# A change to a kernel

A Trainium2 kernel in raw Bass. Each change is traced through the code before it is run; then its result is given, and at the end why.

## The inputs

From the reference program:

~~~python
kernel_name = 'mk_seq_postln_d1_jaxref_r8_41ce86'
_drawn_inputs = setup_inputs
def setup_inputs(seed: int=0):
    np.random.seed(seed)
    _w = jnp.asarray
    def _L0_attn_setup():
        import jax, jax.numpy as jnp
        import numpy as np
        HEADS = 16
        DIM_HEAD = 64
        B, T, C = (4, 256, 128)
        def apply_rope(x):
            d = x.shape[-1]
            seq_len = x.shape[1]
            inv_freq = 1.0 / 10000.0 ** (jnp.arange(0, d, 2, dtype=jnp.float32) / d)
            pos = jnp.arange(seq_len, dtype=jnp.float32)
            ang = pos[:, None] * inv_freq[None, :]
            sin = jnp.sin(ang)[None]
            cos = jnp.cos(ang)[None]
            x1, x2 = (x[..., 0::2], x[..., 1::2])
            rot = jnp.stack([x1 * cos - x2 * sin, x1 * sin + x2 * cos], axis=-1)
            return rot.reshape(x.shape)
        key = jax.random.key(seed)
        ks = jax.random.split(key, 6)
        inner = HEADS * DIM_HEAD
        w = 0.02
        return {'x': jax.random.normal(ks[0], (B, T, C), dtype=jnp.float32), 'Wq': jax.random.normal(ks[1], (C, inner), dtype=jnp.float32) * w, 'Wk': jax.random.normal(ks[2], (C, inner), dtype=jnp.float32) * w, 'Wv': jax.random.normal(ks[3], (C, inner), dtype=jnp.float32) * w, 'Wo': jax.random.normal(ks[4], (inner, C), dtype=jnp.float32) * w, 'bo': jnp.zeros((C,), dtype=jnp.float32)}
    _L0_attn_in = _L0_attn_setup()
    def _L0_ffn_setup():
        import jax, jax.numpy as jnp
        import numpy as np
        B, S, H, E, K, I = (4, 256, 128, 8, 2, 512)
        GATE_EPS = 1e-06
        LN_EPS = 1e-05
        key = jax.random.key(seed)
        k0, k1, k2, k3 = jax.random.split(key, 4)
        x = jax.random.normal(k0, (B, S, H), jnp.float32)
        gate_w = jax.random.normal(k1, (E, H), jnp.float32) * np.float32(np.sqrt(2.0 / (H + E)))
        expert_bias = jnp.zeros((E,), jnp.float32)
        w_up = jax.random.normal(k2, (E, I, H), jnp.float32) * np.float32(np.sqrt(2.0 / (H + I)))
        w_down = jax.random.normal(k3, (E, H, I), jnp.float32) * np.float32(np.sqrt(2.0 / (H + I)))
        return {'x': x, 'gate_w': gate_w, 'expert_bias': expert_bias, 'w_up': w_up, 'w_down': w_down}
    _L0_ffn_in = _L0_ffn_setup()
    _d = {'L0_attn_x': _L0_attn_in['x'], 'L0_attn_Wq': _L0_attn_in['Wq'], 'L0_attn_Wk': _L0_attn_in['Wk'], 'L0_attn_Wv': _L0_attn_in['Wv'], 'L0_attn_Wo': _L0_attn_in['Wo'], 'L0_attn_bo': _L0_attn_in['bo'], 'L0_ffn_gate_w': _L0_ffn_in['gate_w'], 'L0_ffn_expert_bias': _L0_ffn_in['expert_bias'], 'L0_ffn_w_up': _L0_ffn_in['w_up'], 'L0_ffn_w_down': _L0_ffn_in['w_down']}
    _x0 = _d['L0_attn_x']
    _d['L0_attn_x'] = jax.random.normal(jax.random.fold_in(jax.random.key(seed), 1), (8, 512, 128), dtype=_x0.dtype)
    del _x0
    return _d
def setup_inputs(seed=0):
    import zlib
    import numpy as np
    out = dict(_drawn_inputs(seed))
    spreads = {'L0_attn_bo': (0.0, 0.1), 'L0_ffn_expert_bias': (0.0, 0.1)}
    factors = {'L0_attn_Wq': 8.0, 'L0_attn_Wk': 8.0}
    for name, (base, spread) in spreads.items():
        noise = np.random.default_rng([zlib.crc32(name.encode()), seed]).standard_normal(out[name].shape)
        drawn = base * np.exp(spread * noise) if base else spread * noise
        out[name] = jnp.asarray(drawn.astype(out[name].dtype))
    for name, factor in factors.items():
        out[name] = (out[name] * factor).astype(out[name].dtype)
    return out
~~~

## The kernel

This version passes the check below. Parts that the changes do not touch are left out, as marked.

~~~python
import concourse.bass as bass
from concourse import mybir
from contextlib import ExitStack
from itertools import accumulate
F32 = mybir.dt.float32
F32R = mybir.dt.float32r
ALU = mybir.AluOpType
ACT = mybir.ActivationFunctionType
AX = mybir.AxisListType
P = 128
B, T, C = 8, 512, 128
D = 64
HEADS = 16
PAIRS = HEADS // 2
E, I = 8, 512
# ... lines 16 to 18 left out
UNITS = B * PAIRS
# ... lines 20 to 24 left out
PLAIN = 2
SWAPPED = 2 * 16
# ... lines 27 to 32 left out
def tiles_begun(batches):
    return (batches * T * K + E * (P - 1)) // P
TILES = tiles_begun(B)
TABLE = TILES + -TILES % 4
REGION = B * T + P
SPARE = E * REGION
Y0 = 2 * E * P
SPARES = SPARE + (E - 1) * P
XT, GROUP = 20, 4
HEAD, FRONT = B // 4, B // 2
KNOWN = B - 2
EARLY = (FRONT * T * K - E * (P - 1)) // P
EARLY -= EARLY % GROUP
PARTS = ((0, QB // 2), (QB // 2, QB))
CLASSES = B - FRONT + 1 + len(PARTS)
AB_SEGMENTS, LATE_SEGMENTS = 2 * E, CLASSES * E
COMPLETE = [EARLY + E] * HEAD + [tiles_begun(max(FRONT, b + 1)) for b in range(HEAD, B - 1)]
PART_COMPLETE = [TILES - (QB - end) * K for first, end in PARTS]
DIRECT = 3
FIRST_DIRECT, LAST_ROWS = TILES - DIRECT, (PARTS[-1][1] - PARTS[-1][0]) * P
LAST_ROW = Y0 + (B * T - LAST_ROWS) * K
assert FIRST_DIRECT >= PART_COMPLETE[-2]
BIG = 2.0 ** 20
ROW = C + 2
LN_EPS = 1e-5
SEED, LOGITS_READ, SHIFTED, CHOSEN, RANKS_READ, SLOTS, ROUTE = 5, 6, 8, 19, 24, 32, 32
HIGH_AT, SPLIT_AT = 1, 4
STATS_AT, NORM_AT, TURN_AT, LOGITS_AT, PICK_AT, CHOOSE_AT, RANK_AT, PLACE_AT = 1, 2, 3, 4, 5, 6, 7, 0
HEAD_AT, FRONT_AT = (HEAD + 1) * PAIRS, (FRONT + 1) * PAIRS
# ... lines 62 to 68 stand in the diff
STEPS_AT, STEPS_SET = 12, 4 + 2 * CLASSES + 1
COUNTED_HEAD, COUNTED_FRONT, COUNTED_EARLY, COUNTED_REST, COUNTED_NEXT = 8, 20, 31, 45, (52, 59)
I32 = mybir.dt.int32
BF16 = mybir.dt.bfloat16
LAST_TURN, LAST_LOGITS, LAST_EXP, LAST_RANK, LAST_TABLE, LAST_SENDS = 3, 4, 5, 7, 11, 7
LAST_COPY, LAST_PADS = 11, {21: (0, 1, 2, 3), 22: (4, 5), 23: (6, 7)}
LOAD_AT = {51: (0, 1), 58: (2, 3), 66: (4,)}
SUM_AT = {42: 0, 43: 1, 50: 2, 52: 3, 58: 4, 61: 5, 69: 6}
ADD_AT = {47: 0, 49: 1, 55: 2, 57: 3, 64: 4, 66: 5}
ROOTS_AT = {45: 0, 53: 1, 62: 2}
REFINE_AT = {46: 0, 54: 1, 63: 2}
FACTORS_AT = {54: (0, HEAD), 63: (HEAD, FRONT)}
MEET_AT, CLEAR_AT = 58, 20
NORM2_AT = {58 + i: (i // QB, i % QB, i % QB + 1) for i in range(HEAD * QB)}
NORM2_AT.update({67 + i: (HEAD, i, i + 1) for i in range(QB // 2)})
POOL_NORMS, LAST_NORMS = (0, 0, 0, 1, 1, 1, 0, 0), QB - PARTS[1][0]
AHEAD, XLEAD, W_LOADS = GROUP, 4, 18
# ... lines 86 to 91 stand in the diff
SPACE = 448
WARM = 9
GATE_EPS = 1e-6
ROOT_SEED = float(0x5F3759DF)
NEWTON, STEPS = 3, 4
NEG = -3.0e38
HUGE = 3.0e38
def build_block(nc, xT_h, x_h, wqk_h, wv_h, wo_h, bo_h, cos_h, sin_h, gate_h, ebias_h, wup_h, wdown_h, xrows, yrows, turns, out_h):
    ctx = ExitStack()
    with ctx:
        def sb(name, shape, dtype=F32):
            return ctx.enter_context(nc.sbuf_tensor(name, shape, dtype))
        def in_turn(first, then):
            with ExitStack() as attention_only:
                held = [attention_only.enter_context(nc.sbuf_tensor(*of)) for of in first]
            return held, sb(*then)
        def ps(name, shape=(P, 512)):
            return ctx.enter_context(nc.psum_tensor(name, list(shape), F32))
        def sem(name):
            return ctx.enter_context(nc.semaphore(name))
        ident = sb("ident", [P, P])
        causal = sb("causal", [P, T])
        cos_t = sb("cos_t", [P, T])
        sin_t = sb("sin_t", [P, T])
        bo_t = sb("bo_t", [P, C])
        gate_t = sb("gate_t", [P, E])
        ebias_t = sb("ebias_t", [P, E])
        order = sb("order", [P, E])
        before_t = sb("before_t", [P, P], BF16)
# ... lines 121 to 136 left out
        qT, kT = ([qk[i][:, which, :] for i in range(2)] for which in range(2))
        shared = sb("shared", [P, 3 * QB * VS * P + PAIRS * P])
# ... lines 139 to 142 left out
        q_cos, q_rot, k_rot, k_even = (turning[:, i, :] for i in range(4))
# ... lines 144 to 151 left out
        k_cos = [k_even, k_odd[:, :]]
# ... lines 153 to 193 left out
        xt += [t[:, i * ROW:i * ROW + ROW] for t in (cos_t, sin_t, qT[1], v_old) for i in range(3)]
        xT = [sb(f"xT{i}", [P, P]) for i in range(4)]
        w_tile = [sb(f"w_tile{i}", [P, I]) for i in range(2)] + [qT[0], kT[0]]
        hT = [sb(f"hT{i}", [P, I]) for i in range(2)] + [x_next]
        w_stage = [w_tile[0], w_tile[1], hT[0], hT[1]]
        ys = [sb(f"ys{i}", [P, C])[:, :] for i in range(4)] + [t[:, i * C:i * C + C] for t in (OT[0], OT[1], kT[1], v_old_more) for i in range(4)]
# ... lines 200 to 261 left out
        k_kept, swapped = sem("k_kept"), sem("swapped")
        q_ready, k_ready, v_ready = sem("q_ready"), sem("k_ready"), sem("v_ready")
        scored = sem("scored")
# ... lines 265 to 324 left out
        def last_batch(batch):
            return batch == B - 1
# ... lines 327 to 345 left out
        def prefix(engine, done, n, dst):
            src = 0
            for k in (1, 2, 4, 8, 16, 32):
                if k < n:
                    out = dst[:, 0:n + 1] if 2 * k >= n else sums[1 - src][:, ZERO:ZERO + n + 1]
                    done(engine.tensor_tensor(out, sums[src][:, ZERO:ZERO + n + 1], sums[src][:, ZERO - k:ZERO + n + 1 - k], ALU.add))
                    src = 1 - src
        @block.sync
        def _(sp):
            def attention_loads(u, p, n, batch, first, last):
                if first:
                    sp.dma_start(x_first[:, :], xT_h[:, 0:T]).then_inc(x0_in, 16)
                    sp.dma_start(cos_t[:, :], cos_h).then_inc(rope_in, 16)
                    sp.dma_start(w_stage[0][:, 2 * P:4 * P], wqk_h[:, 2 * P:4 * P]).then_inc(wqk_in[0], 16)
                    sp.dma_start(sin_t[:, :], sin_h).then_inc(rope_in, 16)
                    sp.dma_start(wv, wv_h).then_inc(wv_in, 16)
                    for i in range(1, PAIRS // 2):
                        sp.dma_start(w_stage[i][:, :], wqk_h[:, i * 4 * P:(i + 1) * 4 * P]).then_inc(wqk_in[i], 16)
                    for dst, src in ((bo_t, bo_h), (gate_t, gate_h), (ebias_t, ebias_h)):
                        sp.dma_start(dst[:, :], src).then_inc(consts_in, 16)
                if n == 0 and not last_batch(batch):
                    wait(sp, x_high, batch)
                    wait(sp, x_split, batch)
                    if batch == 1:
                        sp.wait_ge(v_proj, 3 * QB)
                    sp.dma_start(x_next[:, :], xT_h[:, bass.ds(batch * T + T, T)]).then_inc(x_next_in, 16)
                wait(sp, y_done, u - 1)
                sp.dma_start(wo[p][:, :], wo_h[bass.ds((u % PAIRS) * P, P), :]).then_inc(wo_in[p], 16)
                if first:
# ... lines 375 to 382 stand in the diff
                if n == TURN_AT and batch > 0:
                    copy_rows(batch - 1)
                if u == CLEAR_AT:
                    for i in range(LAST_ROWS * K // P):
                        sp.dma_start(yrows[LAST_ROW + i * P:LAST_ROW + i * P + P, :], pad_rows[:, 0:C]).then_inc(cleared, 16)
                if u in EARLY_PLACES_AT:
                    sp.wait_ge(tables_ready, 1)
                    load_places(*EARLY_PLACES_AT[u])
                if u in EARLY_NUMBERS_AT:
                    of = EARLY_NUMBERS_AT[u]
                    experts.extend(values(mybir.EngineType.SP, tile_expert, of[0], of[1] - of[0], E - 1))
                if not last:
                    store_turned(u, p)
                if first:
                    load_turned(u, p)
                if u + 2 < UNITS:
                    swap(u + 2, p)
                if not first and not last:
                    load_turned(u, p)
                if u in UP_AT:
                    sp.wait_ge(maxed, BLK * u + DONE_BY[0])
                    if 0 in UP_AT[u]:
                        sp.wait_ge(pv_done, UNITS - VS)
                    if 4 in UP_AT[u]:
                        sp.wait_ge(wv_split, 2)
                    if 6 in UP_AT[u]:
                        sp.wait_ge(q_ready, UNITS)
                    load_up(UP_AT[u][0])
                    sp.wait_ge(maxed, BLK * u + BLK)
                    for e in UP_AT[u][1:]:
                        load_up(e)
            rows, experts = [], []
            def store_turned(u, p):
                sp.wait_ge(turned, 2 * u + 2)
                wait(sp, turns_in, LOADED * (u - 1))
                sp.dma_start(turns[p * P:p * P + P, :], turned_pr[:, :, :, :].rearrange("p b c s -> p (b c s)")).then_inc(stored, 16)
            def load_turned(u, p):
                sp.wait_ge(stored, 16 * (u + 1))
                wait(sp, pv_done, u - 1)
                squares = turns[p * P:p * P + P, :].rearrange("(a r) (b n) -> b r a n", r=SQ, b=LANES)
                for b in range(LANES):
                    sp.dma_start(PT[p][SQ * b:SQ * b + SQ, LANES * (QB - 1):, :, :].rearrange("k a c s -> k a (c s)"),
                                 squares[b]).then_inc(turns_in, 16)
# ... lines 426 to 431 stand in the diff
            def load_places(first, end):
                rows.extend(values(mybir.EngineType.SP, tile_row, first, end - first, SPARES))
            def load_x(b):
                rows = x_h.rearrange("(t p) c -> p t c", p=P)
                sp.dma_start(x_acc[:, b * QB:b * QB + QB, :], rows[:, b * QB:b * QB + QB, :]).then_inc(x_in, 16)
            def load_up(e):
                sp.dma_start(wup[:, e * I:e * I + I], wup_h[:, e * I:e * I + I]).then_inc(w_in, 16)
            def copy_rows(b):
                sp.wait_ge(x1_ready, (QB + 1) * (b + 1))
                sp.dma_start(pay[b % 2][:, :, 1, 0:C], pay[b % 2][:, :, 0, 0:C]).then_inc(pay_copied, 16)
                sp.dma_start(x_acc[:, b * QB:b * QB + QB, :], pay[b % 2][:, :, 0, 0:C]).then_inc(x1_kept, 16)
            attention_units(attention_loads)
            for i in range(2):
                sp.wait_ge(rows_sent[i], 16 * QB * K * KNOWN // 2)
            sp.wait_ge(spare_sent, 16 * E)
            sp.wait_ge(tables_ready, 1)
            def load_y(b):
                for t in range(COMPLETE[b] - XT, COMPLETE[b]):
                    sp.wait_ge(ys_sent[t % XT], 16 * (t // XT + 1))
                y_v = yrows[Y0:Y0 + B * T * K, :].rearrange("(t p k) c -> p t (k c)", p=P, k=K)
                sp.dma_start(y_buf(b), y_v[:, QB * b:QB * b + QB, :]).then_inc(y_in[b], 16)
            def load_last(part):
                b, complete = B - 1, min(PART_COMPLETE[part], FIRST_DIRECT)
                for t in range(complete - XT, complete):
                    sp.wait_ge(ys_sent[t % XT], 16 * (t // XT + 1))
                y_v = yrows[Y0:Y0 + B * T * K, :].rearrange("(t p k) c -> p t (k c)", p=P, k=K)
                first, end = PARTS[part]
                sp.dma_start(y_buf(b)[:, first:end, :], y_v[:, QB * b + first:QB * b + end, :]).then_inc(y_last_in[part], 16)
            def send_pad(e):
# ... lines 461 to 468 left out
            def load_rows(t, s):
                if t == 8:
                    sp.wait_ge(scored, BLK * UNITS)
                    sp.wait_ge(k_ready, UNITS)
# ... lines 473 to 516 left out
            sp.dma_start(out_v[:, NT - QB:half, :], f_acc[:, NT - QB:half, :]).then_inc(out_sent, 16)
            sp.wait_ge(end_normed, 1)
            sp.dma_start(out_v[:, half:NT, :], f_acc[:, half:NT, :]).then_inc(out_sent, 16)
            sp.wait_ge(out_sent, 16 * (B + 1))
        @block.gpsimd
        def _(pool):
            nc.gpsimd.memset(ident[:, :], 0.0).then_inc(pool_set, 1)
            nc.gpsimd.memset(causal[:, :], 0.0).then_inc(pool_set, 1)
            nc.gpsimd.iota(order[:, :], pattern=[[-1, E]], base=E, channel_multiplier=0,
                           allow_small_or_imprecise_dtypes=True).then_inc(pool_set, 1)
            nc.gpsimd.memset(pad_rows[:, 0:C + 1], 0.0).then_inc(pad_set, 1)
            nc.gpsimd.iota(pad_rows[:, C + 1:ROW + 2 * E - 1].bitcast(I32), pattern=[[P, 2 * E]], base=0,
                           channel_multiplier=1).then_inc(pad_set, 1)
            nc.gpsimd.memset(before_t[:, :], 1.0).then_inc(pool_set, 1)
            nc.gpsimd.memset(ones_t[:, :], 1.0).then_inc(pool_set, 1)
            for dst, pattern, first, step in (
                    (row_id[:, :, :], [[K * P, NT], [1, K]], Y0, K),
                    (next_row, [[REGION, E]], 0, 0), (region[:, :], [[REGION, E]], 0, 0)):
                nc.gpsimd.iota(dst, pattern=pattern, base=first, channel_multiplier=step,
                               allow_small_or_imprecise_dtypes=True).then_inc(pool_set, 1)
            pool.wait_ge(pool_set, 8)
            nc.gpsimd.affine_select(out=before_t[:, :], in_=before_t[:, :], compare_op=ALU.is_gt, fill=0.0,
                                    base=0, pattern=[[1, P]], channel_multiplier=-1).then_inc(pool_set, 1)
            nc.gpsimd.affine_select(out=ident[:, :], in_=ident[:, :], compare_op=ALU.not_equal, fill=1.0,
                                    base=0, pattern=[[-1, P]], channel_multiplier=1).then_inc(pool_set, 1)
            nc.gpsimd.affine_select(out=causal[:, T - P:T], in_=causal[:, T - P:T], compare_op=ALU.is_ge, fill=NEG,
                                    base=0, pattern=[[-1, P]], channel_multiplier=1).then_inc(pool_set, 1)
            def rotate_q(u, p):
                pool.wait_ge(swapped, SWAPPED * (2 * u + 1 if u < PLAIN else u + PLAIN + 1))
# ... lines 546 to 551 stand in the diff
                pool.wait_ge(swapped, SWAPPED * (u + PLAIN + 1))
                nc.gpsimd.tensor_tensor(kT[p][:, :], k_cos[p], kT[p][:, :], ALU.add).then_inc(k_ready, 1)
            def split_weights(i):
                pool.wait_ge(wqk_in[i], 16)
                if i == 0:
                    pool.wait_ge(w0_in, 16)
                nc.gpsimd.tensor_copy(wqk[:, i, 0, :], w_stage[i][:, :]).then_inc(w_high, 1)
                pool.wait_ge(w_high, i + 1)
                nc.gpsimd.tensor_tensor(wqk[:, i, 1, :], w_stage[i][:, :], wqk[:, i, 0, :], ALU.subtract).then_inc(w_split, 1)
            def split_values(i):
                half = slice(i * VS * P, (i + 1) * VS * P)
                pool.wait_ge(wv_in, 16)
                nc.gpsimd.tensor_copy(wv_parts[:, 0, half], wv[:, half]).then_inc(wv_high, 1)
                pool.wait_ge(wv_high, i + 1)
                nc.gpsimd.tensor_tensor(wv_parts[:, 1, half], wv[:, half], wv_parts[:, 0, half], ALU.subtract).then_inc(wv_split, 1)
            def norm_tile(b, i):
                if i == 0:
                    pool.wait_ge(refined, NEWTON * STEPS * (b + 1))
                    wait(pool, rows_sent[b % 2], 16 * QB * K * (b // 2))
                nc.gpsimd.tensor_scalar(pay[b % 2][:, i, 0, 0:C], x_acc[:, b * QB + i, :], mv[:, i, 0:1], rstd[:, i:i + 1],
                                        ALU.subtract, ALU.mult).then_inc(x1_ready, 1)
            def name_rows(b):
                nc.gpsimd.tensor_copy(pay[b % 2][:, :, :, C + 1].bitcast(I32), row_id[:, b * QB:b * QB + QB, :]).then_inc(x1_ready, 1)
            def norm_half(b, half):
                for i in range(QB // 2 * half, QB // 2 * half + QB // 2):
                    norm_tile(b, i)
                if half == 1:
                    name_rows(b)
            def add_bias(b):
                pool.wait_ge(x_in, 16 * (b + 1))
                part = x_acc[:, b * QB:b * QB + QB, :]
                nc.gpsimd.tensor_tensor(part, part, bo_t[:, :].unsqueeze(1).to_broadcast([P, QB, C]), ALU.add).then_inc(x_set, 1)
# ... lines 584 to 641 left out
                done(nc.gpsimd.tensor_copy(lengths(0), head[:, :]))
                done(nc.gpsimd.tensor_tensor(lengths(1), full[:, :], head[:, :], ALU.subtract))
                prefix(nc.gpsimd, done, AB_SEGMENTS, starts_ab)
                done(nc.gpsimd.tensor_scalar(base[:, 1:AB_SEGMENTS + 1], starts_ab[:, 0:AB_SEGMENTS], float(-P), None, ALU.mult))
                done(nc.gpsimd.tensor_tensor(base[:, 1:E + 1], base[:, 1:E + 1], region[:, :], ALU.add))
                done(nc.gpsimd.tensor_scalar(part[:, :], head[:, :], float(P), None, ALU.mult))
                done(nc.gpsimd.tensor_tensor(part[:, :], part[:, :], region[:, :], ALU.add))
                done(nc.gpsimd.tensor_tensor(base[:, E + 1:2 * E + 1], base[:, E + 1:2 * E + 1], part[:, :], ALU.add))
            def first_rows(i, tiles_):
                rows = first_row[:, E * i:E * i + E]
                done(nc.gpsimd.tensor_scalar(rows, tiles_[:, :], float(P), None, ALU.mult))
                done(nc.gpsimd.tensor_tensor(rows, rows, region_late[:, :], ALU.add))
            def rest_front():
                done(nc.gpsimd.tensor_scalar(left[:, :], starts_ab[:, E:2 * E + 1], float(-EARLY), 0.0, ALU.add, ALU.max))
                done(nc.gpsimd.tensor_tensor(used[:, :], left[:, 1:E + 1], left[:, 0:E], ALU.subtract))
                done(nc.gpsimd.tensor_tensor(used[:, :], full[:, :], used[:, :], ALU.subtract))
                done(nc.gpsimd.tensor_tensor(later[:, :], used[:, :], begun[0][:, :], ALU.subtract))
                done(nc.gpsimd.tensor_scalar(later[:, :], later[:, :], 0.0, 0.0, ALU.add, ALU.max))
                done(nc.gpsimd.tensor_tensor(later[:, :], later[:, :], begun[0][:, :], ALU.add))
                done(nc.gpsimd.tensor_tensor(lengths(0), later[:, :], used[:, :], ALU.subtract))
                done(nc.gpsimd.tensor_tensor(lengths(1), begun[1][:, :], later[:, :], ALU.subtract))
                first_rows(0, used)
                first_rows(1, later)
                first_rows(2, begun[1])
            def count_next(i):
                pool.wait_ge(routed, ROUTE * (FRONT + i - 1))
                whole(begun[i], 1.0)
                done(nc.gpsimd.tensor_tensor(lengths(i), begun[i][:, :], begun[i - 1][:, :], ALU.subtract))
                first_rows(i + 1, begun[i])
# ... lines 671 to 676 stand in the diff
                    count_head()
                if u == FRONT_AT + 1:
                    count_front()
                if u == SUMS_AT:
                    sum_front()
                if u == REST_AT:
                    pool.wait_ge(steps_set, STEPS_SET)
                    rest_front()
                if u == NEXT_AT:
                    count_next(2)
                if u == NEXT_AT + PAIRS:
                    count_next(3)
                if batch > 1 and n == PLACE_AT + 1:
                    rows_ready(batch - 2)
                if batch > 1:
                    for choice in (SENDS_LAST if last_batch(batch) else SENDS).get(n, ()):
                        send_row(batch - 2, choice)
                if batch > 0 and n == NORM_AT:
                    refine_x1(batch - 1)
                if batch > 0 and n == NORM_AT + 1:
# ... lines 697 to 703 stand in the diff
                    turn_k(u + 2)
                if batch > 0 and n == NORM_AT:
                    norm_half(batch - 1, 0)
# ... lines 707 to 714 stand in the diff
                    pool.wait_ge(q_ready, u + 2)
                    split_weights(u - 1)
                if 2 + PAIRS // 2 <= u < 4 + PAIRS // 2:
                    split_values(u - 2 - PAIRS // 2)
            rotate_q(0, 0)
            rotate_q(1, 1)
            rotate_k(1, 1)
            attention_units(attention)
            pool.wait_ge(cleared, 16 * (LAST_ROWS * K // P))
            rows_ready(B - 2)
            u = UNITS - 1
            for choice, (step, count) in enumerate((
                    (maxed, BLK * u), (maxed, BLK * UNITS), (exped, BLK * UNITS), (pt_ready, 2 * UNITS), (pv_done, UNITS),
                    (y_done, UNITS), (y_read, 2 * UNITS), (xT_ready, 2))):
                pool.wait_ge(step, count)
                send_row(B - 2, choice)
            nc.gpsimd.iota(token_id, pattern=[[1, LAST_ROWS]], base=LAST_ROW // K, channel_multiplier=0,
                           allow_small_or_imprecise_dtypes=True).then_inc(tokens_set, 1)
            def send_y(t, s, first, last):
                if t >= FIRST_DIRECT:
                    return
                pool.wait_ge(y_ready, t + 1)
                pool.sem_inc(y_turn, 1)
                nc.gpsimd.indirect_dma_start(
                    out=yrows, out_offset=bass.IndirectOffsetOnAxis(ap=xt[s][:, C + 1:C + 2].bitcast(I32), axis=0),
                    in_=ys[s], in_offset=None).then_inc(ys_sent[s], 16)
                if t < FIRST_DIRECT - 3:
                    space()
                if t == LAST_SENDS:
# ... lines 744 to 761 left out
        def _(pe):
# ... lines 763 to 821 left out
            def score(u, p, group):
                for i, qb in enumerate(GROUPS[group]):
                    at = 3 * P * i
                    for h in range(2):
                        half = slice(D * h, D * h + D)
                        nc.tensor.matmul(SB[2 * (group % 2) + h][:, at:at + (qb + 1) * P], qT[p][half, qb * P:qb * P + P],
                                         kT[p][half, 0:(qb + 1) * P], start=True, stop=True).then_inc(scored, 1)
            def transpose(u, p, group):
                pe.wait_ge(exped, BLK * u + DONE_BY[group])
                if u == UNITS - 1 and group > 0:
                    pe.wait_ge(maxed, BLK * UNITS)
                elif group == 2:
                    pe.wait_ge(pt_ready, 2 * u + 1)
                else:
                    wait(pe, pt_ready, 2 * u)
                    pe.wait_ge(q_read, min(u + 3, UNITS))
                    if u == 0:
                        pe.wait_ge(k_read, 2)
                    if u == UNITS - 2:
                        pe.wait_ge(tables_ready, 1)
                to, at = turn_banks(u, group), 0
                for qb, blocks in turn_blocks(group):
                    for h, kb in blocks:
                        rows = Pr[ORDER.index((h, qb))][:, kb * P:kb * P + P]
                        last = nc.tensor.transpose(to[:, at:at + P], rows, ident[:, :])
                        at += P
                last.then_inc(transposed, 1)
            def attend(u, p):
                pe.wait_ge(v_ready, QB * (u // VS + 1))
                pe.wait_ge(turns_in, LOADED * (u + 1))
                if u < UNITS - 1:
                    pe.wait_ge(k_kept, min(u + 2, UNITS - PLAIN))
# ... lines 854 to 913 left out
            def attention(u, p, n, batch, first, last):
                if first:
                    warm_up()
                    project_q(0, 0, 0)
                    project_k(0, 0, 0)
                    project_q(1, 1, 0)
                    project_k(1, 1, 0)
                    for block in range(QB - 1):
                        if block == 2:
                            pe.wait_ge(q_read, 1)
                        project_v(block, v_bank(block))
                    pe.wait_ge(pool_set, POOL_SET)
                second = ((n + 2) % PAIRS, batch + 1 if n >= PAIRS - 2 else batch)
                pe.wait_ge(q_ready, u + 1)
                pe.wait_ge(k_ready, u + 1)
                wait(pe, maxed, BLK * u)
                score(u, p, 0)
                if u >= 2:
                    project_out(u - 2, p)
                elif first:
                    pe.wait_ge(q_read, 2)
                    project_v(QB - 1, v_bank(QB - 1))
                    pe.wait_ge(k_read, 1)
                    pe.wait_ge(v_ready, 1)
                if batch > 0 and n == TURN_AT + 1:
                    pe.wait_ge(x1T_ready, batch)
                if batch > 0 and n == LOGITS_AT + 1:
                    pe.wait_ge(routed, ROUTE * (batch - 1) + LOGITS_READ)
                if batch > 1 and n == 0:
# ... lines 943 to 952 stand in the diff
                if 1 <= u <= VBLOCKS - QB:
                    project_v(QB + u - 1)
                if not first:
                    transpose(u - 1, 1 - p, 2)
                if u + 2 < UNITS:
                    project_q(u + 2, *second)
                if batch > 0 and n == TURN_AT:
                    transpose_x1(batch - 1, u)
                if batch > 0 and n == LOGITS_AT:
                    logits(batch - 1, u)
                if batch > 0 and n == RANK_AT:
                    rank(batch - 1, u)
                if u == TABLE_AT:
                    turn_places(0, batch - 1, u)
                if not first:
                    attend(u - 1, 1 - p)
            def turn_places(n, b, u):
                pe.wait_ge(places_ready, n + 1)
                bank_free(b, u)
                nc.tensor.transpose(route_bank(b)[0:2, 0:P], places[:, :], ident[:, :]).then_inc(places_turned, 1)
            def transpose_x(t):
                pe.wait_ge(xt_in[t % XT], 16 * (t // XT + 1))
                nc.tensor.transpose(XB[t % 2], xt[t % XT][:, 0:C], ident[:, :]).then_inc(x_tr, 1)
            def up(t):
                if t < W_LOADS:
                    pe.wait_ge(w_tile_in[t % AHEAD], 16 * (t // AHEAD + 1))
                else:
                    pe.wait_ge(w_ready, t - W_LOADS + 1)
                pe.wait_ge(xT_ready, t + 1)
# ... lines 982 to 1061 left out
        def _(act):
# ... lines 1063 to 1082 left out
            def copy_pt(u, p, group):
                act.wait_ge(transposed, 2 * u + group + (1 if u == UNITS - 1 else 0))
                if group == 1:
                    wait(act, pv_done, u - 1)
                source, at = turn_banks(u, group), 0
                for qb, blocks in turn_blocks(group):
                    n = len(blocks) * P
                    last = nc.scalar.activation(pt_block_rows(p, qb), source[:, at:at + n].rearrange("k (c a s) -> k c a s", a=LANES, s=SQ), ACT.Copy)
                    at += n
                last.then_inc(pt_ready, 1)
            def keep_k(u):
                act.wait_ge(k_proj, u + 1)
                act.wait_ge(k_ready, u - 1)
                nc.scalar.activation(k_cos[u % 2], k_bank(u), ACT.Copy).then_inc(k_kept, 1)
            def copy_x1T(b):
                act.wait_ge(x1_tr, b + 1)
                nc.scalar.activation(x1T[:, :], route_bank(b), ACT.Copy).then_inc(x1T_ready, 1)
            def copy_o(u, p):
                act.wait_ge(pv_done, u + 1)
                wait(act, y_done, u - 1)
                nc.scalar.activation(OT[p][:, :], o_bank(u), ACT.Copy).then_inc(o_ready, 1)
            def exp_logits(b):
                act.wait_ge(routed, ROUTE * b + SHIFTED)
                nc.scalar.activation(wt[:, :, :], lg[:, :, :], ACT.Exp).then_inc(gate_exp, 1)
            def attention(u, p, n, batch, first, last):
                if first:
                    for block in range(QB):
                        copy_v(block, v_bank(block))
                if u >= 2:
                    copy_o(u - 2, p)
                if not first:
                    for j in range(FIRST_OF[2], BLK):
                        exp(u - 1, 1 - p, j)
                if n == HIGH_AT and not last_batch(batch):
                    act.wait_ge(x_next_in, 16 * (batch + 1))
                    wait(act, q_proj, PAIRS * batch)
# ... lines 1119 to 1127 stand in the diff
                if 1 <= u <= VBLOCKS - QB:
                    copy_v(QB + u - 1)
                if not first:
                    copy_pt(u - 1, 1 - p, 2)
                if batch > 0 and n == TURN_AT:
                    copy_x1T(batch - 1)
                for j in range(FIRST_OF[1], FIRST_OF[2]):
                    exp(u, p, j)
            attention_units(attention)
            def copy_xT(t):
                act.wait_ge(x_tr, t + 1)
                nc.scalar.activation(xT[t % 4][:, :], XB[t % 2], ACT.Copy).then_inc(xT_ready, 1)
            def gelu(t):
                act.wait_ge(up_done, t + 1)
                nc.scalar.activation(hT[t % 3][:, :], HB[t % 3][:, :], ACT.Gelu).then_inc(gelu_done, 1)
            u = UNITS - 1
            for j in range(FIRST_OF[2], BLK):
                exp(u, 1, j)
            copy_pt(u, 1, 1)
            copy_pt(u, 1, 2)
            copy_xT(0)
            nc.scalar.activation(warm[:, :], eps_t[:, :], ACT.Gelu)
            copy_o(u, 1)
            copy_xT(1)
            gelu(0)
            copy_xT(2)
            def ffn(t, s, first, last):
                if t == LAST_EXP + 1:
                    copy_xT(t + 3)
# ... lines 1157 to 1215 left out
            root_sum_part(1)
            norm2_of(5, 1, act_blocks(5))
            norm2_of(KNOWN, 0, 1)
            root_half_part(0)
            norm2_of(KNOWN, 1, act_blocks(KNOWN))
            root_half_part(1)
            norm2_part(0)
        @block.vector
        def _(dve):
            steps = [0]
            def done(ins):
                steps[0] += 1
                ins.then_inc(chain, 1)
                dve.wait_ge(chain, steps[0])
            swap = [i ^ 1 for i in range(32)]
            def rope_q(u):
                dve.wait_ge(q_proj, u + 1)
                wait(dve, q_ready, u)
                bank = q_bank(u)
                nc.vector.tensor_tensor(q_cos, bank[:, :], cos_t[:, :], ALU.mult)
                nc.vector.tensor_tensor(q_rot, bank[:, :], sin_t[:, :], ALU.mult).then_inc(q_read, 1)
                if u < PLAIN:
                    dve.wait_ge(q_read, u + 1)
                    nc.vector.stream_shuffle(qT[u % 2], q_rot, swap).then_inc(swapped, SWAPPED)
            def second_k():
                dve.wait_ge(k_proj, 2)
                bank = k_bank(1)
                nc.vector.tensor_tensor(k_cos[1], bank[:, :], cos_t[:, :], ALU.mult)
# ... lines 1244 to 1249 stand in the diff
                nc.vector.transpose(turned_pr[:, :, h:2 * QB:2, :].rearrange("p b k s -> p k b s"),
                                    Pr[h].rearrange("p (k b s) -> p k b s", b=LANES, s=SQ)).then_inc(turned, 1)
            def first_k():
                dve.wait_ge(k_proj, 1)
                nc.vector.tensor_tensor(k_cos[0], SB[2][:, :], cos_t[:, :], ALU.mult)
                nc.vector.tensor_tensor(k_rot, SB[2][:, :], sin_t[:, :], ALU.mult).then_inc(k_read, 1)
                dve.wait_ge(k_read, 1)
                nc.vector.stream_shuffle(kT[0], k_rot, swap).then_inc(swapped, SWAPPED)
                dve.wait_ge(swapped, 2 * SWAPPED)
                nc.vector.tensor_tensor(kT[0][:, :], k_cos[0], kT[0][:, :], ALU.add).then_inc(k_ready, 1)
            def mask_max(u, j):
                h, qb = ORDER[j]
                group = [qb in members for members in GROUPS].index(True)
                n, at = (qb + 1) * P, 3 * P * GROUPS[group].index(qb)
                dve.wait_ge(scored, BLK * u + (DONE_BY[group] if len(GROUPS[group]) > 1 else j + 1))
                wait(dve, exped, BLK * (u - 1) + j + 1)
                nc.vector.tensor_tensor_reduce(out=Sm[j], in0=SB[2 * (group % 2) + h][:, at:at + n], in1=causal[:, T - n:T],
                                               scale=-0.125, scalar=HUGE, op0=ALU.add, op1=ALU.min,
                                               accum_out=nmax[:, j:j + 1]).then_inc(maxed, 1)
            def invert(u, p):
                dve.wait_ge(exped, BLK * (u + 1))
                wait(dve, y_read, 2 * u)
                nc.vector.reciprocal(rinv[:, :], rsum[p][:, :]).then_inc(inverted, 1)
            def scale_y(u):
                dve.wait_ge(inverted, u + 1)
                dve.wait_ge(y_done, u + 1)
                if u % PAIRS == 0:
                    dve.wait_ge(x_set, u // PAIRS + 1)
# ... lines 1278 to 1446 left out
                done(nc.vector.scalar_tensor_tensor(out=base[:, 1:LATE_SEGMENTS + 2], in0=starts[:, :],
                                                    scalar=float(-P), in1=first_row[:, :], op0=ALU.mult, op1=ALU.add))
                find_places(starts, SPARES, LATE_SEGMENTS + 1, late_col)
                write_tables(1, route_bank(B - 1), slice(EARLY, TABLE))
            def attention(u, p, n, batch, first, last):
                if first:
                    nc.vector.memset(PT[0][:, 0, 0:LANES, :], 0.0).then_inc(zeros_set, 1)
                    dve.wait_ge(rope_in, 16 * 2)
                    rope_q(0)
                    first_k()
                    rope_q(1)
                    for dst, eps in ((eps_t, LN_EPS), (eps_sum, 4 * LN_EPS), (eps_half, LN_EPS / 4)):
                        nc.vector.memset(dst[:, :], eps)
                    dve.wait_ge(pool_set, POOL_SET)
                mask_max(u, 0)
                mask_max(u, 1)
                if u == 0:
                    second_k()
                if u == 1:
                    rope_q(2)
                if u >= 2:
                    scale_y(u - 2)
                for j in range(FIRST_OF[1], FIRST_OF[2]):
                    mask_max(u, j)
                if not first and not last:
                    for h in range(2):
                        turn(u, h)
                for j in range(FIRST_OF[2], BLK):
                    mask_max(u, j)
# ... lines 1476 to 1481 stand in the diff
                    place_rows(batch - 2)
                if batch > 0:
                    if n == STATS_AT:
                        normalize(batch - 1)
                        seed_root(batch - 1)
                    if n == LOGITS_AT:
                        dve.wait_ge(consts_in, 16 * 3)
                        read_logits(batch - 1)
                        shift_logits(batch - 1)
                    if n == PICK_AT:
                        mark_first(batch - 1)
                        drop_first(batch - 1)
                    if n == CHOOSE_AT:
                        mark_second(batch - 1)
                        choose(batch - 1)
                    if n == RANK_AT:
                        read_ranks(batch - 1)
                if u == EARLY_AT:
                    early_places()
                if u == TABLE_AT:
                    write_tables(0, route_bank(batch - 1), slice(0, EARLY))
                if last:
                    place_rows(batch - 1)
                if not first:
                    invert(u - 1, 1 - p)
            def copy_last():
                u = UNITS - 1
                dve.wait_ge(pv_done, u)
# ... lines 1510 to 1749 left out
~~~

## The check

Each version is built for the chip and then run in the instruction-level simulator with its race detector on. The run must end, and the outputs must be finite and agree with the reference within bounds. A version can fail by a data race, a semaphore race, a deadlock, NaN or inf, wrong values, a read of memory that it has not written, or a refusal by the build. The simulator fills memory that was never written with NaN and refuses most reads of bytes that still belong to an earlier tile.

## Change 1, to the kernel above

~~~diff
--- before.py
+++ after.py
@@ -62,7 +62,8 @@
 CLEARED_AT = FRONT * PAIRS
 SUMS_AT, REST_AT, NEXT_AT = FRONT_AT + 5, FRONT_AT + PAIRS, FRONT_AT + PAIRS + 1
 EARLY_AT, TABLE_AT = FRONT_AT + 6, FRONT_AT + PAIRS
-BIAS_AT = 6
+BIAS_AT = 0
+LONE = UNITS - 2
 UP_AT = {58: (4,), 59: (5,), 60: (0, 1), 61: (2, 3), 62: (6, 7)}
 POOL_SET = 11
 MAGIC = 1.5 * 2.0 ** 23
@@ -86,6 +87,7 @@
 EXPERTS_AT = {W_LOADS - AHEAD + 4 * i: (W_LOADS + 8 * i, min(W_LOADS + 8 * i + 8, TILES)) for i in range((TILES - W_LOADS + 7) // 8)}
 EARLY_PLACES_AT = {50 + 2 * i: (4 * i, 4 * i + 4) for i in range(EARLY // 4)}
 EARLY_NUMBERS_AT = {51 + 2 * i: (3 * i, 3 * i + 3) for i in range(W_LOADS // 3)}
+DOWN_AT = {u: e for e, u in enumerate((13, 14, 15, 21, 22, 23, 29, 30))}
 SENDS = {1: (0,), 3: (1,), 4: (2, 3), 5: (4,), 6: (5,), 7: (6,)}
 SENDS_LAST = {1: (0, 1), 3: (2,), 4: (3, 4, 5), 5: (6, 7)}
 PLACES_AT = {t: (t, min(t + 8, TILES)) for t in range(EARLY, TILES, 8)}
@@ -375,8 +377,8 @@
                     load_x(0)
                 if n == 2 and not last_batch(batch):
                     load_x(batch + 1)
-                if 1 <= u < 1 + E:
-                    e = u - 1
+                if u in DOWN_AT:
+                    e = DOWN_AT[u]
                     sp.dma_start(wdown[:, e * IB:e * IB + IB, :], wdown_h[:, e * IB:e * IB + IB, :]).then_inc(w_in, 16)
                     sp.wait_ge(pad_set, 2)
                     sp.dma_start(xrows[SPARE + e * P:SPARE + e * P + P, :], pad_row(E + e)).then_inc(spare_sent, 16)
@@ -426,6 +428,8 @@
             def swap(u, p):
                 sp.wait_ge(k_read, u + 1)
                 sp.wait_ge(q_read, u + 1)
+                if u == PLAIN + 1:
+                    sp.wait_ge(q_ready, u)
                 wait(sp, scored, BLK * (u - 1))
                 sp.dma_start(qk[p][0:P:2, :, :], qk_rot[1:P:2, :, :]).then_inc(swapped, 16)
                 sp.dma_start(qk[p][1:P:2, :, :], qk_rot[0:P:2, :, :]).then_inc(swapped, 16)
@@ -546,6 +550,8 @@
                 nc.gpsimd.tensor_tensor(qT[p][:, :], q_cos, qT[p][:, :], ALU.add).then_inc(q_ready, 1)
             def turn_k(u):
                 pool.wait_ge(k_kept, u - PLAIN + 1)
+                if u == PLAIN + 1:
+                    pool.wait_ge(q_ready, u)
                 nc.gpsimd.tensor_tensor(k_rot, k_cos[u % 2], sin_t[:, :], ALU.mult)
                 nc.gpsimd.tensor_tensor(k_cos[u % 2], k_cos[u % 2], cos_t[:, :], ALU.mult).then_inc(k_read, 1)
             def rotate_k(u, p):
@@ -671,6 +677,8 @@
             def attention(u, p, n, batch, first, last):
                 if u == STEPS_AT:
                     set_steps()
+                if n == BIAS_AT and batch > 0:
+                    add_bias(batch)
                 if u == CLEARED_AT:
                     clear_sums()
                 if u == HEAD_AT + 1:
@@ -697,7 +705,7 @@
                     norm_half(batch - 1, 1)
                 if n == SPLIT_AT and not last_batch(batch):
                     split_x(batch, u)
-                if PLAIN <= u + 1 < UNITS:
+                if PLAIN < u + 1 < UNITS:
                     rotate_q(u + 1, 1 - p)
                     rotate_k(u + 1, 1 - p)
                 if u + 2 < UNITS:
@@ -707,8 +715,6 @@
                 if u == 1:
                     pool.wait_ge(consts_in, 16 * 3)
                     add_bias(0)
-                if n == BIAS_AT and not last_batch(batch):
-                    add_bias(batch + 1)
                 if 1 < batch < B - 1 and n == PAIRS - 1:
                     send_row(batch - 2, n)
                 if 1 <= u < 1 + PAIRS // 2:
@@ -943,10 +949,12 @@
                     pe.wait_ge(routed, ROUTE * (batch - 2) + RANKS_READ)
                 if u == TABLE_AT + 1:
                     pe.wait_ge(tables_ready, 1)
+                if u >= LONE:
+                    transpose(u - 1, 1 - p, 1)
                 score(u, p, 1)
                 pe.wait_ge(maxed, BLK * u + DONE_BY[0])
                 score(u, p, 2)
-                if not first:
+                if 0 < u < LONE:
                     transpose(u - 1, 1 - p, 1)
                 if u + 2 < UNITS:
                     project_k(u + 2, *second)
@@ -1119,9 +1127,11 @@
                     nc.scalar.activation(x_hi[(batch + 1) % 2][:, :], x_next[:, :], ACT.Copy).then_inc(x_high, 1)
                 if batch > 0 and n == PICK_AT:
                     exp_logits(batch - 1)
+                if u >= LONE:
+                    copy_pt(u - 1, 1 - p, 1)
                 exp(u, p, 0)
                 exp(u, p, 1)
-                if not first:
+                if 0 < u < LONE:
                     copy_pt(u - 1, 1 - p, 1)
                 if u + 2 < UNITS:
                     keep_k(u + 2)
@@ -1244,6 +1254,10 @@
                 nc.vector.tensor_tensor(k_rot, bank[:, :], sin_t[:, :], ALU.mult).then_inc(k_read, 1)
                 dve.wait_ge(k_read, 2)
                 nc.vector.stream_shuffle(kT[1], k_rot, swap).then_inc(swapped, SWAPPED)
+            def rotate_both(u, p):
+                dve.wait_ge(swapped, SWAPPED * (u + PLAIN + 1))
+                nc.vector.tensor_tensor(kT[p][:, :], k_cos[p], kT[p][:, :], ALU.add).then_inc(k_ready, 1)
+                nc.vector.tensor_tensor(qT[p][:, :], q_cos, qT[p][:, :], ALU.add).then_inc(q_ready, 1)
             def turn(u, h):
                 dve.wait_ge(exped, BLK * u + h + 1)
                 wait(dve, stored, 16 * u)
@@ -1476,6 +1490,8 @@
                 if first:
                     for h in range(2):
                         turn(u, h)
+                if u + 1 == PLAIN:
+                    rotate_both(PLAIN, PLAIN % 2)
                 if not first and u + 2 < UNITS:
                     rope_q(u + 2)
                 if batch > 1 and n == PLACE_AT:
~~~

### Trace

1. Hunks in order.
 - `BIAS_AT` becomes 0 and `LONE = UNITS - 2` = 62.
 - `DOWN_AT` maps u = 13, 14, 15, 21, 22, 23, 29, 30 to e = 0..7. The `wdown` and spare-row DMAs (`w_in`, `spare_sent`) move there from u = 1..8.
 - `swap(3)` gains a wait on `q_ready` 3.
 - `turn_k(3)` gains the same wait.
 - `add_bias(batch)` runs at n = 0 of its own batch; it touches `x_acc` and `x_set`.
 - Pool's rotations of unit 2 are dropped by `PLAIN < u + 1`.
 - `add_bias(batch + 1)` at n = 6 is removed.
 - PE, for u >= 62, issues `transpose(u - 1, 1 - p, 1)` before `score(u, p, 1)`.
 - ACT, for u >= 62, issues `copy_pt(u - 1, 1 - p, 1)` before `exp(u, p, 0)`.
 - DVE gains `rotate_both`, called at u = 1 for unit 2, p = 0.

2. Bias counts. Old: `add_bias(0)` at u = 1, then 1..7 at n = 6 of batches 0..6. New: `add_bias(0)` at u = 1, then 1..7 at u = 8, 16, ..., 56. `x_set` still reaches 8 in order. `scale_y(8b)` runs on DVE at u = 8b + 2 and waits `x_set` b + 1. Pool reaches b + 1 at u = 8b, needing only `x_in` 16(b + 1), whose load SP issued at u = 8b - 6. No cycle arises.

3. Can a later load now satisfy the wait on `x_in`? `load_x(b + 1)` is issued at SP u = 8b + 2, and `add_bias(b)` waits at pool u = 8b. At u = 8b + 1, SP's `swap(8b + 3)` waits `k_read` 8b + 4. That increment is `turn_k(8b + 3)`, in pool's u = 8b + 1, after `add_bias(b)`. So pool has passed its wait before the next load is issued. The `x_acc` part for batch b is disjoint from part b - 1, which `copy_rows(b - 1)` writes. Closed for b >= 1; the code of `add_bias(0)` is unaltered.

4. `DOWN_AT` holds all eight e exactly once. Totals on `w_in` and `spare_sent` stay 128 each from this block, and all still precede the `UP_AT` loads at 58..62. `sp.wait_ge(pad_set, 2)` travels with the block. SP still waits `spare_sent` 16·E after the loop. Scatters begin with batch 2, u = 17, so some spare writes now come after them, but the spare rows start at `SPARE = E * REGION`, past the token regions. The waits for `w_in` are left out; this loop prints no reader of `wdown`.

5. Count for unit 2. DVE's four shuffles bring `swapped` to 4·32 = 128. `swap(2)` adds two DMAs of 16, giving 160. `rotate_both(2, 0)` waits 32·(2 + 2 + 1) = 160, so it sees exactly the full two DMAs. Could `swap(3)` contribute early? It now waits `q_ready` 3, produced by the last instruction of `rotate_both`, so its increments come after the 160 wait passed.

6. Who wrote the operands of `rotate_both`? `kT[0]` and `qT[0]` come from `swap(2)`. `k_cos[0]` comes from `turn_k(2)`, whose second instruction increments `k_read` to 3; SP waits for that before `swap(2)`. `q_cos` comes from `rope_q(2)`, followed by the `q_read` 3 increment, also awaited by SP. Thus the full `swapped` count carries both. This matters for `q_cos`, since the Trainium skill's VectorE page says that DVE's drain does not make a same-engine read after write safe; here a semaphore chain stands between.

7. Legality: two SBUF fp32 inputs starting at partition 0 and an SBUF output, an ordinary VectorE add. `score(0)` on PE had read `qT[0]` and `kT[0]`; `swap(2)` waited `scored` BLK·1 before overwriting.

8. Does mixing engines on `k_ready` and `q_ready` make a wait ambiguous? `k_ready`: `first_k` 1, pool `rotate_k(1)` 2, DVE 3, pool `rotate_k(3)` 4. Increment 3 is after 2: `rotate_both` follows `swap(2)`, which follows `turn_k(2)`, queued on pool after `rotate_k(1, 1)`. Increment 4 is after 3: pool's `turn_k(3)` waits `q_ready` 3, which DVE increments after its `k_ready`. `q_ready`: pool 1 and 2, then DVE 3; `rope_q(2)` already waited for 2, and `rotate_q(3)` follows `turn_k(3)`. Both sequences are ordered.

9. The removed pool waits took `swapped` 160 with them, which guarded `k_rot` against `turn_k(3)` while `swap(2)` still read it. `if u == PLAIN + 1: pool.wait_ge(q_ready, u)` restores it through DVE. For `q_rot` and `q_cos`, `rope_q(3)` waits `q_ready` 3. For `k_cos[0]`, `keep_k(4)` waits `k_ready` 3, now DVE's. `split_weights(0)` at pool u = 1 waits `q_ready` 3, already met.

10. Could DVE at u = 1 hang on 160? `swap(2)` needs `k_read` 3: PE's `project_k(2)` at u = 0, ACT's `keep_k(2)`, pool's `turn_k(2)` at u = 0. It needs `q_read` 3: `rope_q(2)`, early in DVE's u = 1, itself needing `q_ready` 2 from before pool's loop. SP's `store_turned(0)` needs `turned` 2, made in DVE's u = 0. Nothing there waits on `rotate_both`. Pool, stopped in `turn_k(3)`, holds back only `swap(3)`, so the chain runs.

11. Late order. Guards 0 < u < 62 and u >= 62 give each of u = 1..63 exactly one group-1 transpose and one copy. At u = 62 PE waits `exped` 61·BLK + `DONE_BY[1]`, reached by ACT at the end of its u = 61; `pt_ready` 122, reached by `copy_pt(60, ., 2)` in ACT's u = 61; `q_read` 64, from `rope_q(63)` at DVE u = 61. ACT's `copy_pt(61, ., 1)` waits `transposed` 123 and `pv_done` 60, both reachable. The exps behind it need maxes from `score(62, p, 0)`, issued before the transpose.

12. At u = 63: `exped` 62·BLK + `DONE_BY[1]` from ACT's u = 62, `pt_ready` 124, `tables_ready` 1 from u = 48, `transposed` 125. No circle. Group 2 still follows group 1 and waits `pt_ready` 2u + 1, so the two increments stay in order.

13. The transposes now precede `pe.wait_ge(maxed, BLK * u + DONE_BY[0])`. Does a bank lose protection? `turn_banks` is left out. Score banks `SB` cannot be its ordinary targets: the earlier order transposed after all scores of unit u had been issued, with only group 0 known to be read. K-side banks are covered by `k_kept` 62, awaited in `attend(60)`; q-side by `q_read` 64; route-bank waits at n = 5 precede both trips. `wait(pe, maxed, BLK * u)` still stands ahead of `score(u, p, 0)`. Source rows `Pr` of group 1 are next overwritten by later exps, behind `copy_pt` on ACT.

14. Forecast: no fault follows from the printed lines. The riskiest new access is `rotate_both` beside `turn_k(3)` and `swap(3)`; both are held by the new waits on `q_ready` 3. The remaining uncertainty is the unseen bank map and the `w_in` readers. A pass is expected.

Verdict before the run: it passes the check (chance of passing: 85 in 100).

### Result

The version passed the check. It also gave the right result on a Trainium2 chip.

## Why change 1 passed

A near version failed with a data race:

~~~text
RaceCondition: Single-core race (core 0)
WRITE(shared) without proper synchronization with prior op READ(shared) that updates swapped to 144, but this WRITE only waited on swapped >= 128. The prior op is SDMA packets on HWDGE queue of SP (qSPDynamicHW) engines 0,1,2,3,4,5,6,7,8,9,10,11,12,13,14,15 (#19 on engine 0).
Prior Instruction I-76 :  SP DMACopy wait:S[scored]>=8 out=[dt.float32@qk0_set:[[2048, 64], [1, 1024]]] in=[dt.float32@shared_set+12800:[[14336, 64], [1, 1024]]] queue=qSPDynamicHW mode=Copy oob_is_err=True cce_op=AluOpType.bypass single_packet=False ant_dge_precooked=False  update:S[swapped]+=16
[cut]
~~~

From that version to this one:

~~~diff
--- before.py
+++ after.py
@@ -551,4 +551,6 @@
             def turn_k(u):
                 pool.wait_ge(k_kept, u - PLAIN + 1)
+                if u == PLAIN + 1:
+                    pool.wait_ge(q_ready, u)
                 nc.gpsimd.tensor_tensor(k_rot, k_cos[u % 2], sin_t[:, :], ALU.mult)
                 nc.gpsimd.tensor_tensor(k_cos[u % 2], k_cos[u % 2], cos_t[:, :], ALU.mult).then_inc(k_read, 1)
~~~

Unit 2 was the easiest place to break. `swap(2)` issues two DMAs that read `qk_rot`, and `turn_k(3)` on Pool then rewrites `k_rot`. Before the change Pool's own rotations of unit 2 stood ahead of `turn_k(3)` and waited on `swapped` 32·(2 + 2 + 1) = 160, both DMAs complete. `PLAIN < u + 1` removes those rotations and their waits from Pool.

In this version `if u == PLAIN + 1:` with `pool.wait_ge(q_ready, u)` puts the order back. The third `q_ready` increment comes from the last instruction of `rotate_both`, which stands behind DVE's wait on `swapped` 160.

The near version lacked that wait in `turn_k`. Its message names a read of `shared` by an SP DMA into `qk0_set`, waiting on `scored` >= 8 and raising `swapped` to 144: the first DMA of `swap(2)`, since 128 + 16 = 144. The unordered write had waited only for 128, which is Pool's last such wait, 32·(1 + 2 + 1) in `rotate_k(1, 1)`. The writer is cut from the message; it is likely the first multiplication of `turn_k(3)`, into `k_rot`.

The deciding rule is the message's: an engine's write needs a wait covering the completion of an SP DMA's earlier read of those bytes. The Trainium skill's DMA page agrees that only the full count means completion. The passing version also ran correctly on the chip; the near version's chip behaviour is not run.

The trace in hindsight. Step 9 decided it: it saw that the waits on `swapped` 160 left Pool with the removed rotations and that the `q_ready` 3 wait in `turn_k(3)` replaces them. Steps 5 and 8 give the counts behind it, and they recount correctly.

Step 10 is false in "holds back only swap(3)". Pool's queue is in order, so later Pool work at u = 1, such as `add_bias(0)` and `split_weights(0)`, is held too; its no-hang conclusion survives.

Step 13 rested on the unseen `turn_banks`, and step 4 on unseen `w_in` readers. The pass settles both for the simulated run, and the correct chip result shows no failure in that run.

To carry over. When a computation moves to another engine, list the waits that left the old engine's queue with it, and check that each later write by that engine to a buffer an SP DMA reads still has a wait, direct or through another semaphore, covering that DMA's completion.
